# A change to a kernel

A Trainium2 kernel in raw Bass. Each change is traced through the code before it is run; then its result is given, and at the end why.

## The inputs

From the reference program:

~~~python
kernel_name = 'mk_macaron_d1_jaxref_r8_9aa959'
~~~

The reference program's inputs, by name, type and shape:

~~~text
L0_attn_x: float32 [8, 512, 128]
L0_attn_w_q: float32 [128, 128]
L0_attn_w_k: float32 [128, 32]
L0_attn_w_v: float32 [128, 32]
L0_attn_w_o: float32 [128, 128]
L0_ffn_ln1_w: float32 [128]
L0_ffn_ln1_b: float32 [128]
L0_ffn_w_qkv: float32 [128, 384]
L0_ffn_w_proj: float32 [128, 128]
L0_ffn_ln2_w: float32 [128]
L0_ffn_ln2_b: float32 [128]
L0_ffn_gate_w: float32 [128, 8]
L0_ffn_gate_b: float32 [8]
L0_ffn_w1: float32 [8, 128, 512]
L0_ffn_w2: float32 [8, 512, 128]
~~~

## The kernel

This version passes the check below. Parts that the changes do not touch are left out, as marked.

~~~python
from collections import namedtuple
from contextlib import ExitStack
import numpy as np
import concourse.bass as bass
from concourse import mybir
F32 = mybir.dt.float32
F32R = mybir.dt.float32r
U32 = mybir.dt.uint32
ALU = mybir.AluOpType
ACT = mybir.ActivationFunctionType
AX = mybir.AxisListType
P = 128
B, S, D = 8, 512, 128
H, HD = 16, 8
QT = S // P
NT = B * QT
G, J = 4, 4
NG = B * G
KV = 4
E, HID = 8, 512
HT = HID // P
V1 = HD + 1
NBLK = NT + E
# ... lines 24 to 40 left out
REGION = NT * P + P
def wait(eng, sem, value):
    if isinstance(value, int) and value <= 0:
        return
    eng.wait_ge(sem, value)
# ... lines 46 to 48 left out
def cols(tile, start, n):
    return tile[:, bass.ds(start, n)]
# ... lines 51 to 65 left out
def inverse_root(eng, link, c, value, out):
    half, odd = c.root[:, 0:QT], c.root[:, QT:2 * QT]
    link(eng.tensor_scalar(half, value, EPS, None, ALU.add))
    link(eng.tensor_tensor(out, half, c.minus_half[:, :], ALU.pow))
    link(eng.tensor_tensor(odd, out, out, ALU.mult))
    link(eng.tensor_tensor(odd, odd, half, ALU.mult))
    link(eng.tensor_scalar(odd, odd, -0.5, 1.5, ALU.mult, ALU.add))
    link(eng.tensor_tensor(out, out, odd, ALU.mult))
def chain(eng, sem):
    count = [0]
    def link(ins):
        count[0] += 1
        ins.then_inc(sem, 1)
        eng.wait_ge(sem, count[0])
# ... lines 80 to 84 left out
def load_x(sp, c, a, b):
    sp.dma_start(by_token(cols(c.X, b * S, S)), a["x"][b].rearrange("(t p) d -> p t d", p=P)).then_inc(c.x_loaded[b], 16)
def setup(nc, c, a):
    with ExitStack() as ctx:
# ... lines 89 to 104 left out
        def _(pool):
            nc.gpsimd.memset(c.ident[:, :], 0.0)
            nc.gpsimd.memset(c.upper[:, :], 1.0)
            nc.gpsimd.memset(c.minus_half[:, :], -0.5)
            nc.gpsimd.memset(c.ones[:, :], 1.0)
            nc.gpsimd.memset(c.before[:, 0:E], 0.0)
# ... lines 111 to 113 left out
            nc.gpsimd.iota(c.rows[:, :, D].bitcast(U32), pattern=[[P, NT]], base=0, channel_multiplier=1)
            nc.gpsimd.iota(c.empty[:, :, D].bitcast(U32), pattern=[[P, 2 * E]], base=NT * P, channel_multiplier=1)
            nc.gpsimd.affine_select(out=c.ident[:, :], in_=c.ident[:, :], compare_op=ALU.not_equal, fill=1.0,
                                    base=0, pattern=[[-1, P]], channel_multiplier=1)
            nc.gpsimd.affine_select(out=c.upper[:, :], in_=c.upper[:, :], compare_op=ALU.is_gt, fill=0.0,
                                    base=0, pattern=[[1, P]], channel_multiplier=-1)
            nc.gpsimd.iota(c.blocks_i[:, :], pattern=[[1, NBLK]], base=0, channel_multiplier=0)
            nc.gpsimd.iota(c.thresh_i[:, :], pattern=[[P, NT]], base=0, channel_multiplier=0)
# ... lines 122 to 128 left out
        def _(dve):
# ... lines 130 to 134 left out
            nc.vector.tensor_copy(c.down[:, :], c.down_i[:, :])
            nc.vector.tensor_copy(c.first[:, :], c.first_i[:, :])
# ... lines 137 to 144 left out
def later_loads(c, a):
    loads = [(c.w1[:, e * HID:(e + 1) * HID], a["w1"][e]) for e in range(E)]
    loads += [(cols(c.w2, e * HID, HID).rearrange("p (k n) -> p k n", k=HT), a["w2"][e].rearrange("(k p) n -> p k n", p=P))
# ... lines 148 to 158 left out
Turn = namedtuple("Turn", "first end engine done")
CONSUMER = {"max": "dve", "rows": "dve", "out": "dve", "gate": "dve", "z": "act", "q": "act", "qs": "act", "k": "act",
            "ks": "act", "v": "act", "a": "act", "proj": "act", "n": "act", "rank": "act"}
BETWEEN = (((-4, 0),), ((-4, 2), (-3, 0), (-3, 2)), ((-2, 0),), ((-2, 2),))
class Plan:
    def __init__(self, kinds):
        self.kinds = kinds
        self.last = G * len(kinds)
# ... lines 167 to 176 left out
        for n in range(self.last):
            for kt in range(QT):
                if n + AHEAD < self.last:
                    self.put([("max", n + AHEAD, kt, j) for j in range(J)])
                self.group(n, kt)
        for n in range(self.last, self.last + 8):
            self.both(n)
    def ffn(self, b):
        return self.kinds[b]
    def has(self, b):
        return 0 <= b < len(self.kinds)
    def attended(self, n):
        f = len(self.kinds) - 1
        if n == self.last + 1:
            return f
        return (n - 7) // G if n % G == 3 and 0 <= (n - 7) // G < f else None
    def renormed(self, n):
        f = len(self.kinds) - 2
        if n == self.last + 2:
            return f
        g = (n - 9) // G
        return g if n % G == 1 and self.has(g) and g != f and self.ffn(g) else None
    def ranked(self, n):
# ... lines 200 to 209 stand in the diff
            return f
        g = (n - 8) // G
        return g if n % G == 0 and 0 <= g < f and self.ffn(g) else None
    def put(self, names):
        for i, name in enumerate(names):
            width = 1 + (i == len(names) - 1 and len(names) % 2)
            engine = CONSUMER[name[0]]
            first = len(self.release)
            self.done[engine] += width
            self.turns[name] = Turn(first, first + width, engine, self.done[engine])
            self.release += [(engine, self.done[engine])] * width
# ... lines 221 to 223 left out
    def slot(self, n, kt):
        names = []
        r = n % G
        if kt == 0 and self.ranked(n) is not None:
            names += [("rank", self.ranked(n))]
        if self.attended(n) is not None:
            names += [("a" if kt == 0 else "proj", self.attended(n))]
        if self.renormed(n) is not None:
            names += [("n" if kt == 0 else "gate", self.renormed(n))]
        if r == 0 and self.has((n + 8) // G):
            names += [("z" if kt == 0 else "q", (n + 8) // G)]
        if r == 1 and self.has((n + 7) // G) and not self.ffn((n + 7) // G):
            names += [("qs" if kt == 0 else "k", (n + 7) // G)]
        if r == 2 and self.has((n + 6) // G):
            b = (n + 6) // G
            names += [("v" if kt else "k" if self.ffn(b) else "ks", b)]
        return names
    def group(self, n, kt):
        names = []
        if kt == 0 and 1 <= n + 1 < self.last:
            names += [("rows", n + 1)]
        if kt == 2 and 1 <= n <= self.last:
            names += [("out", n - 1)]
        if kt in (0, 2):
            names += self.slot(n, kt)
        self.groups[n, kt] = names
        self.put(names)
    def both(self, n):
        self.group(n, 0)
        self.group(n, 2)
def stream(nc, c, a, label, kinds):
    plan = Plan(kinds)
    turns, last = plan.turns, plan.last
    nb = len(kinds)
    first_ffn = kinds.index(True)
    gathers = label > 0
# ... lines 260 to 266 stand in the diff
        prob = c.work[:, :].rearrange("p (r j n) -> p r j n", r=4, j=J)
        q4, k4 = (v[:, :].rearrange("p (s a n) -> p s a n", s=SLOTS, a=PAIRS) for v in (c.Q, c.K))
        v4 = c.V[:, :].rearrange("p (b k g j e) -> p b k g j e", b=VSLOTS, k=QT, g=G, j=J)
        full, hi, lo = ([v[:, i * S:(i + 1) * S] for i in range(2)] for v in (c.full, c.hi, c.lo))
        def outputs(f):
            return c.rows[:, f % B * QT:(f % B + 1) * QT, 0:D]
        def tokens(tile, b):
            return cols(tile, b % B * S, S)
        def parts(j):
            r = TILE * (j % 2)
            return slice(r, r + TILE)
        def mcol(n, j, qt):
# ... lines 279 to 281 left out
        def released(eng, *name):
            t = turns[name]
            eng.wait_ge(s.freed if t.engine == "dve" else s.evacuated, t.done)
        def stored(eng, i, b):
# ... lines 286 to 288 left out
            wait(eng, s.stored[i], size * (b - 1))
        def store(eng, i, b, done, parts):
            at = b % B * G
            for part in parts:
                for copy in range(2 - i):
                    r = HD * ((2 - i) * part + copy)
                    eng.dma_start((c.q_scratch, c.k_scratch)[i][at:at + G, :, r:r + HD, :].rearrange("g t d n -> (g t) (d n)"),
# ... lines 296 to 303 left out
        def combine_batch(eng, link, done, b):
            n, y, x = outputs(b), by_token(tokens(c.Y, b)), by_token(tokens(c.X, b))
            link(eng.tensor_tensor(n, n, y, ALU.add))
            link(eng.tensor_scalar(n, n, 0.5, None, ALU.mult))
            done(eng.tensor_tensor(x, x, n, ALU.add))
        def norm_batch(eng, link, b, root):
            r, both = c.rstd[:, 0:QT], c.rstd[:, QT:2 * QT]
            mean, var = c.moments[:, 0, :, 0], c.moments[:, 0, :, 1]
            x, y, n = by_token(tokens(c.X, b)), by_token(tokens(c.Y, b)), by_token(c.normed[:, :])
            root(var, r)
            link(eng.tensor_tensor(n, x, each(mean), ALU.subtract))
            if plan.ffn(b):
                link(eng.tensor_tensor(y, n, each(r), ALU.mult))
                link(eng.tensor_tensor(both, r, r, ALU.mult))
                link(eng.tensor_tensor(both, both, var, ALU.mult))
                root(both, r)
                eng.tensor_tensor(n, y, each(r), ALU.mult).then_inc(s.normed, 1)
            else:
                eng.tensor_tensor(n, n, each(r), ALU.mult).then_inc(s.normed, 1)
        def te(x):
            return x.rearrange("p (t e) -> p t e", e=E)
        def inner(x, n):
            return x.rearrange("p (a o) -> p a o", o=1).broadcast_to((P, x.shape[1], n))
        def outer(x, n):
            return x.rearrange("p (o a) -> p o a", o=1).broadcast_to((P, n, x.shape[1]))
        def sum_experts(eng, link, out, x, temp):
            four, two = (temp[:, a:b].rearrange("p (t e) -> p t e", t=QT) for a, b in ((76, 92), (92, 100)))
            link(eng.tensor_tensor(four, te(x)[:, :, 0:4], te(x)[:, :, 4:8], ALU.add))
            link(eng.tensor_tensor(two, four[:, :, 0:2], four[:, :, 2:4], ALU.add))
            link(eng.tensor_tensor(out, two[:, :, 0], two[:, :, 1], ALU.add))
        def prior(t):
            return cols(c.before, t * E, E)
        def count(eng, link, f):
            i = f - first_ffn
            eng.wait_ge(s.onehot, i + 1)
            wait(eng, s.chosen, i)
            onehot = cols(c.onehot, i % 2 * QT * E, QT * E)
            for t in range(QT):
                ins = eng.tensor_tensor(prior(QT * i + t + 1), prior(QT * i + t), onehot[:, t * E:(t + 1) * E], ALU.add)
                if t < QT - 1:
                    link(ins)
            ins.then_inc(s.chosen, 1)
# ... lines 346 to 355 stand in the diff
        def rotate_batch(eng, link, i):
            link(eng.tensor_tensor(full[i], full[i], c.cos[:, :], ALU.mult))
            link(eng.tensor_tensor(c.swap[:, :], c.swap[:, :], c.sin[:, :], ALU.mult))
            eng.tensor_tensor(full[i], full[i], c.swap[:, :], ALU.add).then_inc(s.roped, 1)
        def whole_ready(eng, i, b):
            if plan.ffn(b):
                released(eng, "k" if i else "q", b)
            else:
                eng.wait_ge(s.hi, 2 * b + i + 1)
        def write_tails(eng, half):
            eng.wait_ge(s.tabled, 1)
            for expert in range(half, E, 2):
                row = eng.value_load(c.tail_at[0:1, expert:expert + 1], min_val=0, max_val=E * REGION - P)
                eng.dma_start(c.sorted_x[bass.ds(row, P), :], c.empty[:, expert, :]).then_inc(s.tails, 16)
        @block.sync
        def _(sp):
            def load(n):
# ... lines 373 to 375 left out
                if n == 1 or n % G == 0:
                    stored(sp, 0, n // G + 1)
# ... lines 378 to 380 left out
                if n == 1 or n % G == 0:
                    stored(sp, 1, n // G + 1)
# ... lines 383 to 387 left out
            def rows_of_max(n):
                g = n % SLOTS
                if n:
                    released(sp, "rows", n)
                else:
                    sp.wait_ge(s.first, 2)
# ... lines 394 to 398 left out
            if gathers:
                for b in range(EARLY + 1):
                    load_outputs(sp, c, b, s.gathered[b])
# ... lines 402 to 422 left out
            for n in range(last):
                if n + 1 < last:
                    rows_of_max(n + 1)
                if n + 4 < last:
# ... lines 427 to 432 left out
            for g in range(SLOTS):
                sp.wait_ge(s.max_rows[g], 32 * len(range(g, last, SLOTS)))
# ... lines 435 to 437 left out
            sp.wait_ge(s.tails, 16 * E)
        @block.gpsimd
        def _(pool):
            link = chain(pool, s.links)
            r = c.rstd[:, 0:QT]
            def combine_outputs(b):
                pool.wait_ge(s.gathered[b], 16)
# ... lines 445 to 451 left out
            def norm_again(f):
                i = f - first_ffn
# ... lines 454 to 458 left out
                nc.gpsimd.tensor_tensor(n, n, each(r), ALU.mult).then_inc(s.renormed, 1)
                pool.wait_ge(s.renormed, i + 1)
            def scatter(f):
                i = f - first_ffn
                pool.wait_ge(s.located, i + 1)
                for t in range(QT * i, QT * (i + 1)):
                    nc.gpsimd.indirect_dma_start(
                        c.sorted_x[:, :], bass.IndirectOffsetOnAxis(ap=c.pos[:, t:t + 1], axis=0),
                        c.rows[:, t, :], None).then_inc(s.scattered, 16)
            def rotate(i, b):
                released(pool, "ks" if i else "qs", b)
                rotate_batch(nc.gpsimd, link, i)
            def low_part(i, b):
                whole_ready(pool, i, b)
                stored(pool, i, b)
                nc.gpsimd.tensor_tensor(lo[i].bitcast(F32R), full[i], hi[i], ALU.subtract).then_inc(s.lo[i], 1)
                pool.wait_ge(s.lo[i], b + 1)
                store(pool, i, b, s.stored[i], (0, 1))
            def add(f):
                released(pool, "proj", f)
                res = tokens(c.Y if plan.ffn(f) else c.X, f)
                nc.gpsimd.tensor_tensor(res, res, c.added[:, :], ALU.add).then_inc(s.added, 1)
                pool.wait_ge(s.added, f + 1)
            if label == 0:
                nc.gpsimd.memset(c.K[:, :].bitcast(F32), -1.0).then_inc(c.k_clear, 1)
                nc.gpsimd.memset(c.V[:, :], 1.0).then_inc(c.v_clear, 1)
            if gathers:
                combine_outputs(EARLY)
            for n in range(-4, last + 8):
                k = n % G
                if plan.normed_again(n) is not None:
# ... lines 490 to 506 stand in the diff
                    b = (n + 7) // G
                    if b and plan.has(b) and plan.ffn(b):
                        low_part(0, b)
                    elif b and plan.has(b):
                        rotate(0, b)
                    if gathers and EARLY < (n + 11) // G < B:
                        combine_outputs((n + 11) // G)
                if k == 2:
                    b = (n + 6) // G
                    if b and plan.has(b) and plan.ffn(b):
                        low_part(1, b)
# ... lines 518 to 524 stand in the diff
                    if (n + 9) // G > EARLY and plan.has((n + 9) // G):
                        norm((n + 9) // G)
                if plan.attended(n) is not None:
                    add(plan.attended(n))
            pool.wait_ge(s.scattered, 16 * NT)
        @block.tensor
        def _(pe):
            def bank_for(*name):
                t = turns[name]
                for u in range(t.first, t.end):
                    if u >= RING:
                        engine, done = plan.release[u - RING]
                        pe.wait_ge(s.freed if engine == "dve" else s.evacuated, done)
                return ring[t.first % RING]
            def fill(ins, *name):
                t = turns[name]
                ins.then_inc(s.filled, t.end - t.first)
            def max_score(n, qt, j):
                bank = bank_for("max", n, qt, j)
                fill(nc.tensor.matmul(bank, q4[parts(j), n % SLOTS, j // 2, qt * P:(qt + 1) * P],
                                      k4[parts(j), n % SLOTS, j // 2, :], start=True, stop=True), "max", n, qt, j)
            def turn_max(n):
                pe.wait_ge(s.split, n + 1)
                bank = bank_for("rows", n) if n else outp
# ... lines 549 to 551 left out
                else:
                    ins.then_inc(s.first, 1)
            def score(n, kt, j):
                x = (n * QT + kt) * J + (j ^ 1)
                wait(pe, s.probs, x - EXPS + 1)
                nc.tensor.matmul(scp[x % EXPS][:, :], k4[parts(j), n % SLOTS, j // 2, kt * P:(kt + 1) * P],
                                 q4[parts(j), n % SLOTS, j // 2, :], start=True, stop=True).then_inc(s.scores, 1)
            def weigh(n, kt, half):
                if half == 0:
                    pe.wait_ge(s.probs, (n * QT + kt + 1) * J)
                    if kt == 0:
                        wait(pe, s.out_copied, n)
                    if kt == 0 and n % G == 0:
                        released(pe, "v", n // G)
# ... lines 566 to 571 left out
            def turn_out(n):
                bank = bank_for("out", n)
# ... lines 574 to 577 left out
            def turn_normed(b):
                bank = bank_for("z", b)
# ... lines 580 to 583 left out
            def project(kind, b):
                if kind in ("q", "k"):
                    w = c.wqk if plan.ffn(b) else c.wqk_mid
# ... lines 587 to 589 left out
                bank = bank_for(kind, b)
                released(pe, "z", b)
                fill(nc.tensor.matmul(bank, w[:, i * D:(i + 1) * D], c.zT[:, :], start=True, stop=True), kind, b)
            def project_v(b):
                wv, nv = (c.wv_ffn, D) if plan.ffn(b) else (c.wv, KV * HD)
                bank = bank_for("v", b)
                released(pe, "z", b)
# ... lines 597 to 600 left out
            def turn_attended(f):
                bank = bank_for("a", f)
                released(pe, "out", G * f + G - 1)
# ... lines 604 to 607 left out
            def project_out(f):
                bank = bank_for("proj", f)
                released(pe, "a", f)
                if label == 0 and f == 0:
                    pe.wait_ge(c.late, 16 * c.late_loads)
                weight = c.wproj if plan.ffn(f) else c.wo
                for t in range(QT):
                    ins = nc.tensor.matmul(bank[:, t * P:(t + 1) * P], c.turned[:, t * P:(t + 1) * P], weight[:, :],
                                           start=True, stop=True)
                fill(ins, "proj", f)
            def turn_renormed(f):
                bank = bank_for("n", f)
                pe.wait_ge(s.renormed, f - first_ffn + 1)
                n = outputs(f)
                for t in range(QT):
                    ins = nc.tensor.transpose(bank[:, t * P:(t + 1) * P], n[:, t, :], c.ident[:, :])
                fill(ins, "n", f)
            def gate(f):
                bank = bank_for("gate", f)
                released(pe, "n", f)
# ... lines 628 to 641 stand in the diff
            def group(n, kt):
                for kind, i in plan.groups.get((n, kt), ()):
                    if kind == "rows":
                        turn_max(i)
                    elif kind == "rank":
                        rank(i)
                    elif kind == "out":
                        turn_out(i)
                    elif kind == "z":
                        turn_normed(i)
                    elif kind == "v":
                        project_v(i)
                    elif kind == "a":
                        turn_attended(i)
                    elif kind == "proj":
                        project_out(i)
                    elif kind == "n":
                        turn_renormed(i)
                    elif kind == "gate":
                        gate(i)
# ... lines 662 to 669 left out
            def step(n, kt):
                m = n + AHEAD
                if kt == 0:
                    pe.wait_ge(s.max_rows[n % SLOTS], 32 * (n // SLOTS + 1))
                    if m < last:
                        loaded(m)
                for half in range(2):
                    for i, j in enumerate((2 * half + 1, 2 * half)):
                        if half == 1:
                            score(n, kt, j)
                        if m < last:
# ... lines 681 to 685 left out
                    elif n:
# ... lines 687 to 702 left out
            for n in range(last):
                for kt in range(QT):
                    step(n, kt)
            for half in range(2):
                weigh(last - 1, QT - 1, half)
            for n in range(last, last + 8):
# ... lines 709 to 711 left out
        def _(act):
            def evacuated(ins, *name):
                t = turns[name]
                ins.then_inc(s.evacuated, t.end - t.first)
            def copy_out(n):
# ... lines 717 to 719 left out
                nc.scalar.activation(c.outT[:, :], outp[:, :], ACT.Copy).then_inc(s.out_copied, 1)
            def copy_z(b, bank):
                if b:
                    filled(act, "v", b - 1)
                if plan.ffn(b):
                    ins = nc.scalar.activation(c.zT[:, :], bank, ACT.Identity, bias=c.ln[:, 1:2], scale=c.ln[:, 0:1])
                else:
                    ins = nc.scalar.activation(c.zT[:, :], bank, ACT.Copy)
                evacuated(ins, "z", b)
            def copy_qk(kind, b, bank):
                i = int(kind[0] == "k")
                if len(kind) > 1:
                    wait(act, s.roped, 2 * b + i)
                    evacuated(nc.scalar.activation(c.swap[:, :], bank, ACT.Copy), kind, b)
                    return
                stored(act, i, b)
                ins = nc.scalar.activation(full[i], bank, ACT.Copy)
                if plan.ffn(b):
                    ins = nc.scalar.activation(hi[i].bitcast(F32R), bank, ACT.Copy)
                evacuated(ins, kind, b)
            def high_part(i, b):
                act.wait_ge(s.roped, 2 * b + i + 1)
                nc.scalar.activation(hi[i].bitcast(F32R), full[i], ACT.Copy).then_inc(s.hi, 1)
            def copy_v(b, bank):
                if label == 0 and b == 0:
                    act.wait_ge(c.v_clear, 1)
                v = cols(c.V, b % VSLOTS * VCOLS, VCOLS)
                if plan.ffn(b):
                    ins = nc.scalar.activation(v.rearrange("p (h e) -> p h e", e=V1)[:, :, 0:HD],
                                               bank.rearrange("p (h d) -> p h d", d=HD), ACT.Copy)
                else:
                    h = QT * G
                    ins = nc.scalar.activation(v.rearrange("p (h j e) -> p h j e", h=h, j=J)[:, :, :, 0:HD],
                                               bank[:, 0:h * HD].rearrange("p (h j d) -> p h j d", h=h, j=1)
                                               .broadcast_to((P, h, J, HD)), ACT.Copy)
                evacuated(ins, "v", b)
            def copy_attended(f, bank):
                if f == nb - 1:
                    filled(act, "gate", f - 2)
                elif f:
                    filled(act, "gate" if plan.ffn(f - 1) else "proj", f - 1)
                evacuated(nc.scalar.activation(c.turned[:, :], bank, ACT.Copy), "a", f)
            def copy_added(f, bank):
# ... lines 763 to 771 stand in the diff
                elif f == nb - 1:
                    filled(act, "gate", nb - 2)
                evacuated(nc.scalar.activation(c.turned[:, :], bank, ACT.Identity, bias=c.ln[:, 3:4],
                                               scale=c.ln[:, 2:3]), "n", f)
            def group(n, kt):
                if kt == 0 and n % G == 2 and plan.has((n + 6) // G) and not plan.ffn((n + 6) // G):
                    high_part(0, (n + 6) // G)
                if kt == 0 and n % G == 3 and plan.has((n + 5) // G) and not plan.ffn((n + 5) // G):
                    high_part(1, (n + 5) // G)
                for kind, i in plan.groups.get((n, kt), ()):
                    if CONSUMER[kind] != "act":
                        continue
                    filled(act, kind, i)
                    bank = ring[turns[kind, i].first % RING]
                    if kind == "z":
                        copy_z(i, bank)
                    elif kind == "v":
                        copy_v(i, bank)
                    elif kind == "a":
                        copy_attended(i, bank)
                    elif kind == "proj":
                        copy_added(i, bank)
                    elif kind == "n":
                        copy_renormed(i, bank)
                    elif kind == "rank":
# ... lines 797 to 808 left out
            def roots(b):
                for i in range(1 + plan.ffn(b)):
                    act.wait_ge(s.var_ready, sum(1 + plan.ffn(x) for x in range(b)) + i + 1)
# ... lines 812 to 827 left out
            for n in range(last):
                for kt in range(QT):
                    wait(act, s.pv, QT * n + kt - 3)
# ... lines 831 to 838 left out
            copy_out(last - 1)
            for n in range(last, last + 8):
# ... lines 841 to 844 left out
        def _(dve):
            def freed(ins, *name):
                t = turns[name]
                ins.then_inc(s.freed, t.end - t.first)
            def take_max(n, qt, half):
                j = 2 * half
                u = turns["max", n, qt, j].first
                filled(dve, "max", n, qt, j + 1)
                at = mcol(n, j, qt)
                k = u % RING
                nc.vector.tensor_reduce(c.maxima[:, at:at + 9:8],
                                        c.banks[:, k * S:(k + 2) * S].rearrange("p (m n) -> p m n", m=2),
                                        AX.X, ALU.max).then_inc(s.freed, 2)
            def split_max(n):
                released(dve, "max", n, QT - 1, J - 1)
                whole = cols(c.maxima, 16 * (n % 2), 16).rearrange("p (t m) -> p t m", t=2)
                parts = cols(c.split, 32 * (n % 2), 32).rearrange("p (t i m) -> p t i m", t=2, i=2)
# ... lines 862 to 865 left out
            def copy_rows(n):
                if n >= 2:
                    dve.wait_ge(s.max_rows[(n - 2) % SLOTS], 32 * ((n - 2) // SLOTS + 1))
                if n:
                    bank = ring[turns["rows", n].first % RING]
                    filled(dve, "rows", n)
                else:
                    bank = outp
                    dve.wait_ge(s.first, 1)
                ins = nc.vector.tensor_copy(cols(c.maxT, n % 2 * P, P), bank[0:32, 0:P])
                if n:
                    freed(ins, "rows", n)
                else:
                    ins.then_inc(s.first, 1)
            def normalise(n):
                filled(dve, "out", n)
                turned = ring[turns["out", n].first % RING].rearrange("p (t j r) -> p t j r", t=QT, j=J)
                rec = cols(c.recip, n % 2 * QT * J, QT * J).rearrange("p (t j) -> p t j", t=QT)
                nc.vector.reciprocal(rec, turned[:, :, :, HD]).then_inc(s.recip, 1)
                dve.wait_ge(s.recip, n + 1)
                dst = outputs(n // G).rearrange("p t (g j d) -> p t g j d", g=G, j=J)[:, :, n % G, :, :]
                freed(nc.vector.tensor_tensor(dst, turned[:, :, :, 0:HD],
                                              rec.rearrange("p t (j o) -> p t j o", o=1).broadcast_to((P, QT, J, HD)),
                                              ALU.mult), "out", n)
            def add_gate_bias(f):
                if label == 0 and f == 0:
                    dve.wait_ge(c.late, 16 * c.late_loads)
# ... lines 893 to 903 stand in the diff
                        copy_rows(i)
                    elif kind == "out":
# ... lines 906 to 914 stand in the diff
                            table()
            def statistics(which, src, tiles):
                for t in tiles:
                    ins = nc.vector.bn_stats(c.stats[:, which, t, :], src[:, t * D:(t + 1) * D])
                return ins
            def moments(which, i, ready):
                dve.wait_ge(s.stats[which], i + 1)
                wait(dve, ready, i)
                for t in range(QT):
                    ins = nc.vector.bn_aggr(c.moments[:, which, t, :], c.stats[:, which, t, :])
                ins.then_inc(s.moments[which], 1)
            def before_norm(b, kt):
                x = tokens(c.X, b)
                if kt == 2:
                    if gathers and b < B:
                        wait(dve, s.combined, b - EARLY + 1)
                    elif gathers:
# ... lines 932 to 934 left out
                    wait(dve, s.moments[0], b)
                    statistics(0, x, (0, 1))
                if kt == 3:
                    statistics(0, x, (2, 3)).then_inc(s.stats[0], 1)
                    moments(0, b, s.normed)
            def before_norm_again(f, kt):
                y, i = tokens(c.Y, f), f - first_ffn
                if kt == 0:
                    dve.wait_ge(s.added, f + 1)
                    wait(dve, s.moments[1], i)
                    statistics(1, y, (0, 1))
# ... lines 946 to 965 stand in the diff
                link(nc.vector.tensor_tensor(tail, total, c.first[:, :], ALU.add))
                nc.vector.tensor_copy(c.tail_at[:, :], tail[0:1, :]).then_inc(s.tabled, 1)
                nc.vector.memset(ones8, 1.0)
                link(nc.vector.tensor_tensor(big.rearrange("p (e t) -> p e t", e=E), inner(total, NT),
                                             outer(c.thresh[:, :], E), ALU.is_gt))
                link(nc.vector.tensor_reduce(nblk, big.rearrange("p (e t) -> p e t", e=E), AX.X, ALU.add))
                link(nc.vector.tensor_tensor_scan(ends, ones8, nblk, 0.0, ALU.mult, ALU.add))
                link(nc.vector.tensor_tensor(te(reached), inner(c.blocks[:, :], E), outer(ends, NBLK), ALU.is_ge))
                link(nc.vector.tensor_reduce(owner, te(reached), AX.X, ALU.add))
                link(nc.vector.tensor_tensor(te(whole), te(reached), outer(ends, NBLK), ALU.mult))
                link(nc.vector.tensor_reduce(done, te(whole), AX.X, ALU.max))
                link(nc.vector.tensor_tensor(done, c.blocks[:, :], done, ALU.subtract))
                link(nc.vector.tensor_scalar(done, done, float(P), None, ALU.mult))
                link(nc.vector.scalar_tensor_tensor(out=row, in0=owner, scalar=float(REGION), in1=done, op0=ALU.mult, op1=ALU.add))
                nc.vector.tensor_copy(c.row_at[:, :], row[0:1, :])
                link(nc.vector.tensor_scalar(owner, owner, float(E - 1), float(HID), ALU.min, ALU.mult))
                nc.vector.tensor_copy(c.expert_at[:, :], owner[0:1, :])
            def norms(n, kt):
                if n % G == 2 and plan.has((n + 10) // G):
                    before_norm((n + 10) // G, kt)
                if plan.normed_again(n) is not None:
                    before_norm_again(plan.normed_again(n), kt)
# ... lines 988 to 994 left out
            def rotate_first(i):
                released(dve, "ks" if i else "qs", 0)
# ... lines 997 to 1001 left out
            def root_first(value, out):
                roots[0] += 1
                nc.vector.tensor_scalar(c.root[:, 0:QT], value, EPS, None, ALU.add).then_inc(s.var_ready, 1)
                dve.wait_ge(s.std_ready, roots[0])
                link(nc.vector.reciprocal(out, c.root[:, QT:2 * QT]))
            def early(b):
                if gathers:
                    dve.wait_ge(s.gathered[b], 16)
# ... lines 1010 to 1019 left out
            for i in range(2):
                if not plan.ffn(0):
# ... lines 1022 to 1025 left out
                norms(-2, kt)
            all_maxima(0)
            split_max(0)
            copy_rows(0)
            all_maxima(1)
            split_max(1)
            for n in range(last):
                for kt in range(QT):
                    if n + AHEAD < last:
                        take_max(n + AHEAD, kt, 0)
                        take_max(n + AHEAD, kt, 1)
                        if kt == QT - 1:
# ... lines 1038 to 1047 stand in the diff
        s = sems(ctx, nc, f"e{stage}", "loaded:8 turned uT hidden gelu hidden_turned hT out out_copied stored:8")
        block = ctx.enter_context(nc.Block())
        w = c.work
        x_sb = [w[:, i * W:(i + 1) * W] for i in range(ring)]
        uT = [w[:, 1152 + i * P:1152 + (i + 1) * P] for i in range(2)]
        h_sb = [w[:, 1536 + i * HID:1536 + (i + 1) * HID] for i in range(2)]
        hT = [w[:, 2560 + i * HID:2560 + (i + 1) * HID] for i in range(2)]
        y_sb = [w[:, 3584 + i * D:3584 + (i + 1) * D] for i in range(ring)]
        Tp, hp, hTp, yp = [c.bank[0], c.bank[1]], [c.bank[2], c.bank[3]], [c.bank[4], c.bank[5]], [c.bank[6], c.bank[7]]
        @block.sync
        def _(sp):
            for i in range(NBLK):
                wait(sp, s.stored[i % ring], 16 * (i // ring))
# ... lines 1061 to 1063 left out
        def _(pool):
            for i in range(NBLK):
                pool.wait_ge(s.out_copied, i + 1)
                nc.gpsimd.indirect_dma_start(
                    c.by_token[:, :], bass.IndirectOffsetOnAxis(ap=x_sb[i % ring][:, D:D + 1].bitcast(U32), axis=0),
                    y_sb[i % ring], None).then_inc(s.stored[i % ring], 16)
            for r in range(ring):
                pool.wait_ge(s.stored[r], 16 * NBLK // ring)
        @block.tensor
        def _(pe):
            def expert(i):
                return pe.value_load(c.expert_at[0:1, i:i + 1], min_val=0, max_val=(E - 1) * HID)
            def turn(i):
                pe.wait_ge(s.loaded[i % ring], 16 * (i // ring + 1))
                wait(pe, s.uT, i - 1)
                nc.tensor.transpose(Tp[i % 2][:, 0:P], x_sb[i % ring][:, 0:D], c.ident[:, :]).then_inc(s.turned, 1)
            def hidden(i):
                at = expert(i)
                pe.wait_ge(s.uT, i + 1)
                wait(pe, s.gelu, i - 1)
                nc.tensor.matmul(hp[i % 2][:, :], uT[i % 2], cols(c.w1, at, HID), start=True, stop=True).then_inc(s.hidden, 1)
            def turn_hidden(i):
                pe.wait_ge(s.gelu, i + 1)
                wait(pe, s.hT, i - 1)
# ... lines 1088 to 1090 left out
            def output(i):
                at = expert(i)
                pe.wait_ge(s.hT, i + 1)
                wait(pe, s.out_copied, i - 1)
                for t in range(HT):
                    ins = nc.tensor.matmul(yp[i % 2][:, 0:D], hT[i % 2][:, t * P:(t + 1) * P], cols(c.w2, at + t * D, D),
# ... lines 1097 to 1111 left out
        def _(act):
            def affine(i):
                act.wait_ge(s.turned, i + 1)
                wait(act, s.hidden, i - 1)
                nc.scalar.activation(uT[i % 2], Tp[i % 2][:, 0:P], ACT.Identity, bias=c.ln[:, 3:4],
                                     scale=c.ln[:, 2:3]).then_inc(s.uT, 1)
            def gelu(i):
                act.wait_ge(s.hidden, i + 1)
                wait(act, s.hidden_turned, i - 1)
# ... lines 1121 to 1130 left out
        def _(dve):
            def copy_hidden(i):
                dve.wait_ge(s.hidden_turned, i + 1)
                wait(dve, s.out, i - 1)
                nc.vector.tensor_copy(hT[i % 2], hTp[i % 2][:, :]).then_inc(s.hT, 1)
            def copy_out(i):
                dve.wait_ge(s.out, i + 1)
                wait(dve, s.stored[i % ring], 16 * (i // ring))
# ... lines 1139 to 1144 left out
def finish(nc, c, out):
    with ExitStack() as ctx:
        s = sems(ctx, nc, "fin", "loaded:8 summed combined stored")
# ... lines 1148 to 1153 left out
        def _(dve):
            for b in range(B):
                dve.wait_ge(s.loaded[b], 16)
                n, y, x = c.rows[:, QT * b:QT * (b + 1), 0:D], by_token(cols(c.Y, b * S, S)), by_token(cols(c.X, b * S, S))
                nc.vector.tensor_tensor(n, n, y, ALU.add).then_inc(s.summed, 1)
                dve.wait_ge(s.summed, b + 1)
                nc.vector.scalar_tensor_tensor(out=x, in0=n, scalar=0.5, in1=x, op0=ALU.mult, op1=ALU.add)\
                    .then_inc(s.combined, 1)
        @block.scalar
        def _(act):
            for b in range(B):
                act.wait_ge(s.combined, b + 1)
                act.dma_start(out[b].rearrange("(t p) d -> p t d", p=P), by_token(cols(c.X, b * S, S))).then_inc(s.stored, 16)
            act.wait_ge(s.stored, 16 * B)
def build(nc, a, out):
    with ExitStack() as ctx:
        def sb(name, shape, dt=F32):
            return ctx.enter_context(nc.sbuf_tensor(name, shape, dt))
# ... lines 1172 to 1178 left out
        c.X, c.Y, c.N = sb("X", [P, B * S]), sb("Y", [P, B * S]), sb("N", [P, NT * W])
        c.rows = c.N[:, :].rearrange("p (t w) -> p t w", w=W)
        c.Q, c.K = (sb(n, [P, SLOTS * KSLOT], F32R) for n in ("Q", "K"))
        c.V = sb("V", [P, VSLOTS * VCOLS])
        c.work = sb("work", [P, QT * J * S])
        c.outT = sb("outT", [P, S])
        c.w1, c.w2 = sb("w1", [P, E * HID]), sb("w2", [P, E * HID])
        c.wqk, c.wv_ffn, c.wproj, c.wo = sb("wqk", [P, 2 * D]), sb("wv_ffn", [P, D]), sb("wproj", [P, D]), sb("wo", [P, D])
        c.wqk_mid, c.wqk_rot, c.wv = sb("wqk_mid", [P, 2 * D]), sb("wqk_rot", [P, 2 * D]), sb("wv", [P, KV * HD])
        c.gate_w, c.gate_b, c.ln = sb("gate_w_sb", [P, E]), sb("gate_b_sb", [P, E]), sb("ln", [P, 4])
        c.cos, c.sin = sb("cos_sb", [P, S]), sb("sin_sb", [P, S])
        c.stats, c.moments = sb("stats", [P, 2, QT, 6]), sb("moments", [P, 2, QT, 2])
        c.rstd, c.root, c.minus_half = sb("rstd", [P, 2 * QT]), sb("root", [P, 2 * QT]), sb("minus_half", [P, QT])
        c.normed, c.zT, c.swap, c.turned, c.added = (sb(n, [P, S]) for n in ("normed", "zT", "swap", "turned", "added"))
        c.full, c.hi, c.lo = (sb(n, [P, 2 * S]) for n in ("full", "hi", "lo"))
        c.zero = sb("zero", [P, KSLOT // 8])
        c.ident, c.upper, c.ones = sb("ident", [P, P]), sb("upper", [P, P]), sb("ones", [P, P])
        c.maxima = sb("maxima", [P, 32])
        c.split = sb("split", [P, 64], F32R)
# ... lines 1198 to 1204 stand in the diff
        whole = c.work[:, 0:NBLK + NT + 2 * E].bitcast(U32)
        c.blocks_i, c.thresh_i = whole[:, 0:NBLK], whole[:, NBLK:NBLK + NT]
        c.down_i, c.first_i = (whole[:, NBLK + NT + E * i:NBLK + NT + E * (i + 1)] for i in range(2))
        c.blocks, c.thresh, c.down = sb("blocks", [P, NBLK]), sb("thresh", [P, NT]), sb("down", [P, E])
        c.banks = banks = ctx.enter_context(nc.psum_tensor("banks", [P, 8 * 512], F32))
        c.bank = [banks[:, i * 512:(i + 1) * 512] for i in range(8)]
        c.q_scratch = nc.dram_tensor("q_scratch", [NG, 2, IMAGE, KSLOT], F32).ap()
        c.k_scratch = nc.dram_tensor("k_scratch", [NG, 2, 2 * HD, KSLOT], F32).ap()
        c.sorted_x = nc.dram_tensor("sorted_x", [E * REGION + E * P, W], F32).ap()
        c.by_token = nc.dram_tensor("by_token", [NT * P + 2 * E * P, D], F32).ap()
        setup(nc, c, a)
# ... lines 1216 to 1260 left out
~~~

## The check

Each version is built for the chip and then run in the instruction-level simulator with its race detector on. The run must end, and the outputs must be finite and agree with the reference within bounds. A version can fail by a data race, a semaphore race, a deadlock, NaN or inf, wrong values, a read of memory that it has not written, or a refusal by the build. The simulator fills memory that was never written with NaN and refuses most reads of bytes that still belong to an earlier tile.

## Change 1, to the kernel above

~~~diff
--- before.py
+++ after.py
@@ -200,10 +200,7 @@
         f = len(self.kinds) - 2
         if n == self.last + 3:
             return f
-        if n == self.last + 7:
-            return f + 1
-        g = (n - 11) // G
-        return g if n % G == 3 and 0 <= g < f and self.ffn(g) else None
+        return f + 1 if n == self.last + 7 else None
     def normed_again(self, n):
         f = len(self.kinds) - 1
         if n == self.last + 2:
@@ -260,7 +257,7 @@
     with ExitStack() as ctx:
         s = sems(ctx, nc, f"s{label}", "filled freed evacuated first max_hi split recip max_rows:5 q_loaded:5 k_loaded:5 "
                  "scores probs pv out_copied links dve_links first_stored:2 var_ready std_ready normed renormed stats:2 moments:2 added combined roped hi lo:2 "
-                 "stored:2 gathered:8 onehot chosen located scattered tabled tails")
+                 "stored:2 gathered:8 choices onehot chosen located scattered tabled tails")
         block = ctx.enter_context(nc.Block())
         ring, scp = c.bank[0:RING], c.bank[RING:RING + EXPS]
         outp = c.bank[7]
@@ -346,10 +343,10 @@
             eng.wait_ge(s.chosen, i + 1)
         def locate(eng, link, f, temp):
             i = f - first_ffn
-            released(eng, "rank", f)
+            released(eng, *(("gate", f + 1) if f < nb - 2 else ("rank", f)))
             place, total = temp[:, 40:40 + QT * E], temp[:, 72:72 + QT]
             onehot = cols(c.onehot, i % 2 * QT * E, QT * E)
-            link(eng.tensor_tensor(te(place), te(c.rank[:, 0:QT * E]), outer(c.first[:, :], QT), ALU.add))
+            link(eng.tensor_tensor(te(place), te(cols(c.rank, i % 2 * QT * E, QT * E)), outer(c.first[:, :], QT), ALU.add))
             link(eng.tensor_tensor(place, place, onehot, ALU.mult))
             sum_experts(eng, link, total, place, temp)
             eng.tensor_copy(c.pos[:, QT * i:QT * (i + 1)], total).then_inc(s.located, 1)
@@ -490,17 +487,11 @@
                     norm_again(plan.normed_again(n))
                 if k == 0 and gathers and EARLY < (n + 12) // G < B:
                     load_outputs(pool, c, (n + 12) // G, s.gathered[(n + 12) // G])
-                f = (n - 12) // G
-                if k == 0 and 0 <= f < nb - 2 and plan.ffn(f):
-                    locate(nc.gpsimd, link, f, c.temp[0])
-                    scatter(f)
                 if n == last + 3:
+                    scatter(nb - 3)
                     scatter(nb - 2)
                 if n == last + 7:
                     scatter(nb - 1)
-                f = (n - 10) // G
-                if k == 2 and 0 <= f < nb - 2 and plan.ffn(f):
-                    count(nc.gpsimd, link, f)
                 if k == 1:
                     if n == -3:
                         norm(EARLY)
@@ -518,7 +509,14 @@
                     elif b and plan.has(b):
                         low_part(0, b)
                         rotate(1, b)
+                    f = (n - 14) // G
+                    if 0 <= f < nb - 3 and plan.ffn(f):
+                        locate(nc.gpsimd, link, f, c.temp[0])
+                        scatter(f)
                 if k == 3:
+                    f = (n - 11) // G
+                    if 0 <= f < nb - 2 and plan.ffn(f):
+                        count(nc.gpsimd, link, f)
                     b = (n + 5) // G
                     if b and plan.has(b) and not plan.ffn(b):
                         low_part(1, b)
@@ -628,14 +626,19 @@
                 for t in range(QT):
                     ins = nc.tensor.matmul(bank[:, t * E:(t + 1) * E], c.turned[:, t * P:(t + 1) * P], c.gate_w[:, :],
                                            start=True, stop=True)
+                if first_ffn < f < nb - 1:
+                    ins = ranks(bank[:, QT * E:2 * QT * E], f - 1)
                 fill(ins, "gate", f)
-            def rank(f):
+            def ranks(out, f):
                 i = f - first_ffn
-                bank = bank_for("rank", f)
                 pe.wait_ge(s.chosen, i + 1)
                 n = QT * E
-                nc.tensor.matmul(bank[:, 0:n], c.upper[:, :], cols(c.onehot, i % 2 * n, n), start=True, stop=False)
-                ins = nc.tensor.matmul(bank[:, 0:n], c.ones[:, :], cols(c.before, i * n, n), start=False, stop=True)
+                nc.tensor.matmul(out, c.upper[:, :], cols(c.onehot, i % 2 * n, n), start=True, stop=False)
+                return nc.tensor.matmul(out, c.ones[:, :], cols(c.before, i * n, n), start=False, stop=True)
+            def rank(f):
+                bank = bank_for("rank", f)
+                n = QT * E
+                ins = ranks(bank[:, 0:n], f)
                 if f == nb - 1:
                     ins = nc.tensor.matmul(bank[:, n:n + E], c.ones[:, :], prior(NT), start=True, stop=True)
                 fill(ins, "rank", f)
@@ -763,9 +766,13 @@
                 wait(act, s.added, f)
                 evacuated(nc.scalar.activation(c.added[:, :], bank, ACT.Copy), "proj", f)
             def copy_rank(f, bank):
-                wait(act, s.located, f - first_ffn)
-                n = QT * E + (E if f == nb - 1 else 0)
-                evacuated(nc.scalar.activation(c.rank[:, 0:n], bank[:, 0:n], ACT.Copy), "rank", f)
+                i = f - first_ffn
+                wait(act, s.located, i - 1)
+                n = QT * E
+                ins = nc.scalar.activation(cols(c.rank, i % 2 * n, n), bank[:, 0:n], ACT.Copy)
+                if f == nb - 1:
+                    ins = nc.scalar.activation(c.rank[:, 2 * n:2 * n + E], bank[:, n:n + E], ACT.Copy)
+                evacuated(ins, "rank", f)
             def copy_renormed(f, bank):
                 if f == nb - 2:
                     filled(act, "proj", nb - 1)
@@ -893,11 +900,15 @@
                 filled(dve, "gate", f)
                 i = f - first_ffn
                 bank = ring[turns["gate", f].first % RING]
-                freed(nc.vector.tensor_tensor(
+                ins = nc.vector.tensor_tensor(
                     cols(c.logits, i % 2 * QT * E, QT * E).rearrange("p (t e) -> p t e", t=QT),
                     bank[:, 0:QT * E].rearrange("p (t e) -> p t e", t=QT),
                     c.gate_b[:, :].rearrange("p (o e) -> p o e", o=1).broadcast_to((P, QT, E)),
-                    ALU.add), "gate", f)
+                    ALU.add)
+                if 0 < i and f < nb - 1:
+                    wait(dve, s.located, i - 2)
+                    ins = nc.vector.tensor_copy(cols(c.rank, (i - 1) % 2 * QT * E, QT * E), bank[:, QT * E:2 * QT * E])
+                freed(ins, "gate", f)
             def group(n, kt):
                 for kind, i in plan.groups.get((n, kt), ()):
                     if kind == "rows":
@@ -906,9 +917,12 @@
                         normalise(i)
                     elif kind == "gate":
                         add_gate_bias(i)
-                        choose(i)
                         if i >= nb - 2:
+                            for step in range(5):
+                                choose(i, step)
                             count(nc.vector, link, i)
+                        if i == nb - 2:
+                            locate(nc.vector, link, nb - 3, c.temp[1])
                     elif kind == "rank" and i >= nb - 2:
                         locate(nc.vector, link, i, c.temp[1])
                         if i == nb - 1:
@@ -946,20 +960,32 @@
                 if kt == 1:
                     statistics(1, y, (2, 3)).then_inc(s.stats[1], 1)
                     moments(1, i, s.renormed)
-            def choose(f):
+            def choose(f, step):
                 i = f - first_ffn
-                released(dve, "gate", f)
-                wait(dve, s.located, i - 1)
+                wait(dve, s.choices, 4 * i + step)
                 lg, onehot = cols(c.logits, i % 2 * QT * E, QT * E), cols(c.onehot, i % 2 * QT * E, QT * E)
                 top, best, mask = c.temp[1][:, 0:QT], c.temp[1][:, QT:2 * QT], c.temp[1][:, 8:8 + QT * E]
-                link(nc.vector.tensor_reduce(top, te(lg), AX.X, ALU.max))
-                link(nc.vector.tensor_tensor(te(mask), te(lg), inner(top, E), ALU.is_equal))
-                link(nc.vector.tensor_tensor(te(mask), te(mask), outer(c.down[:, :], QT), ALU.mult))
-                link(nc.vector.tensor_reduce(best, te(mask), AX.X, ALU.max))
-                nc.vector.tensor_tensor(te(onehot), te(mask), inner(best, E), ALU.is_equal).then_inc(s.onehot, 1)
+                if step == 0:
+                    released(dve, "gate", f)
+                    wait(dve, s.onehot, i)
+                    nc.vector.tensor_reduce(top, te(lg), AX.X, ALU.max).then_inc(s.choices, 1)
+                elif step == 1:
+                    nc.vector.tensor_tensor(te(mask), te(lg), inner(top, E), ALU.is_equal).then_inc(s.choices, 1)
+                elif step == 2:
+                    nc.vector.tensor_tensor(te(mask), te(mask), outer(c.down[:, :], QT), ALU.mult).then_inc(s.choices, 1)
+                elif step == 3:
+                    nc.vector.tensor_reduce(best, te(mask), AX.X, ALU.max).then_inc(s.choices, 1)
+                else:
+                    wait(dve, s.located, i - 1)
+                    nc.vector.tensor_tensor(te(onehot), te(mask), inner(best, E), ALU.is_equal).then_inc(s.onehot, 1)
+            def choices(n, kt):
+                f, at = (n - 9) // G, QT * (n - 9) + kt
+                step = {3: 0, 4: 1, 5: 2, 8: 3, 9: 4}.get(at - QT * G * f)
+                if step is not None and 0 <= f < nb - 2 and plan.ffn(f):
+                    choose(f, step)
             def table():
                 w = c.work
-                total, big = c.rank[:, QT * E:QT * E + E], w[:, 0:E * NT]
+                total, big = c.rank[:, 2 * QT * E:2 * QT * E + E], w[:, 0:E * NT]
                 reached, whole = w[:, 512:512 + NBLK * E], w[:, 1024:1024 + NBLK * E]
                 nblk, ends, ones8, tail = (w[:, 1536 + E * i:1536 + E * (i + 1)] for i in range(4))
                 owner, done, row = (w[:, 1600 + NBLK * i:1600 + NBLK * (i + 1)] for i in range(3))
@@ -1038,10 +1064,12 @@
                             split_max(n + AHEAD)
                     group(n, kt)
                     norms(n, kt)
+                    choices(n, kt)
             for n in range(last, last + 8):
                 for kt in range(QT):
                     group(n, kt)
                     norms(n, kt)
+                    choices(n, kt)
 def experts(nc, c, stage):
     with ExitStack() as ctx:
         ring = 8
@@ -1198,7 +1226,7 @@
         c.maxT = sb("maxT", [32, 2 * P], F32R)
         c.warm = sb("warm", [P, 1])
         c.recip = sb("recip", [P, 2 * QT * J])
-        c.logits, c.onehot, c.rank = sb("logits", [P, 2 * QT * E]), sb("onehot", [P, 2 * QT * E]), sb("rank", [P, QT * E + E])
+        c.logits, c.onehot, c.rank = sb("logits", [P, 2 * QT * E]), sb("onehot", [P, 2 * QT * E]), sb("rank", [P, 2 * QT * E + E])
         c.before, c.empty, c.temp = sb("before", [P, (NT + 1) * E]), sb("empty", [P, 2 * E, W]), [sb(f"temp{i}", [P, 100]) for i in range(2)]
         c.pos, c.expert_at, c.row_at = sb("pos", [P, NT], U32), sb("expert_at", [1, NBLK], U32), sb("row_at", [1, NBLK], U32)
         c.tail_at, c.first = sb("tail_at", [1, E], U32), sb("first", [P, E])
~~~

### Trace

**Step 1. The hunks in order.**
1. `ranked`: only `last+3` (batch nb-2) and `last+7` (batch nb-1) remain.
2. New semaphore `choices`.
3. `locate`: waits on gate(f+1) for f < nb-2, and reads `c.rank` slot i%2.
4. Pool: locate/scatter at k==0 and count at k==2 go; `scatter(nb-3)` is added at last+3.
5. Pool: locate/scatter(f) at n=4f+14 for f < nb-3; count(f) at n=4f+11 for f < nb-2.
6. PE: gate(f) also runs `ranks(f-1)` into columns 32:64 of the gate bank.
7. `copy_rank`: two slots, with the total at column 64.
8. `add_gate_bias`: copies the rank of f-1 into `c.rank`.
9. DVE group: five choose steps, count, and locate(nb-3) at gate(nb-2).
10. `choose` is split into steps chained on `choices`; `table` takes its total at 64.
11. `choices(n, kt)` calls in both loops.
12. `c.rank` grows from 40 to 72 columns, 128 bytes per partition.

**Step 2. Plan and ring.** Does dropping most "rank" turns break the pairing that `take_max` needs (`c.banks[:, k * S:(k + 2) * S]`)? `put` pads an odd list by `width = 1 + (... len(names) % 2)`, so every put still consumes an even number of units. `fill`, `freed` and `evacuated` use `t.end - t.first`. Is a missing turn still looked up? `locate` takes ("rank", f) only for f ≥ nb-2, which are exactly the two turns kept.

**Step 3. Gate bank on PE.** gate(f) writes columns 0:32 with start=True; `ranks` writes 32:64 with start=True, then start=False. The PSUM page says the first flag clears bits over the whole bank but leaves data, and that later accumulation adds where the bit is set. Gate products are single matmuls, so nothing of theirs accumulates afterwards. The second rank matmul finds bits 32:64 set by the first and adds. `fill(ins, ...)` sits on the last matmul, and PE matmuls complete in program order, so DVE reads only after both parts.

**Step 4. Who has written the rank inputs?** `pe.wait_ge(s.chosen, i + 1)` with i for f-1 needs count(f-1), on Pool at n=4(f-1)+11=4f+7. gate(f) is at n=4f+9, kt 2. `c.before` columns i*32 onwards come from earlier counts and count i (for i=0, the first 8 columns from the memset in setup), so they are covered. For f=nb-2 the gate is at last+2 and count(nb-3) at n=last-1. The conditions `first_ffn < f < nb - 1` and `0 < i and f < nb - 1` agree, so DVE never copies unwritten columns.

**Step 5. Choose schedule by hand.** Take first_ffn=0, f=0: gate(0) is at n=9, kt 2. Offsets: n=9 kt 3 → step 0; n=10 kt 0, kt 1 → steps 1, 2; n=11 kt 0 → step 3 (8), kt 1 → step 4 (9). Waits on `choices` for i=0: 0, 1, 2, 3, 4, with four increments. For i=1: 4, 5, 6, 7, 8. Each equals the count of earlier increments, so each step sees its predecessor complete. Step 4 increments `onehot`, and the next step 0 has `wait(dve, s.onehot, i)`, so top and mask are not overwritten early. f=nb-3 finishes at last-1, kt 1, before the batch nb-2 steps at last+2.

Is `logits` complete at step 0? The increment is on the later `tensor_copy`, after the add on the same queue. The PSUM page gives VectorE's queue as strict FIFO, and the vector page says the next held op starts only after the pipe empties and that one intervening DVE op removes staleness. Here the copy intervenes and its completion is waited on by `released(dve, "gate", f)`.

**Step 6. Two-slot buffers.** `onehot` slot i%2: step 4 waits `located` ≥ i-1, so locate(i-2) has finished. That locate itself waited on gate of i-1, whose fill followed `ranks(i-2)`, which followed count(i-2). All three readers are done.
`c.rank` slot (i-1)%2 in `add_gate_bias`: the previous reader is locate(i-3), and `wait(dve, s.located, i - 2)` covers indices 0..i-3. In `copy_rank`, slot i%2 was last read by locate(i-2), covered by `wait(act, s.located, i - 1)`. The ACT write for nb-1 shares the slot of nb-3, and that wait includes locate(nb-3) on DVE.
Locate's reads: the writer is the DVE copy, whose `freed` is waited on. For nb-2 and nb-1 the writer is ACT, through `evacuated`.

**Step 7. Semaphores with two incrementing engines.** `located`: Pool for f ≤ nb-4, then DVE for nb-3, nb-2 and nb-1. Could DVE's locate(nb-3) overtake Pool's locate(nb-4)? Before it, choose(nb-2, 4) waits `located` ≥ (nb-2-first)-1, which counts nb-4. The increments are ordered. `chosen`: DVE's count(nb-2) has `wait(eng, s.chosen, i)`, which includes Pool's count(nb-3). It holds as well.

**Step 8. Cycles.** Pool count(f) at n=4f+11 needs DVE at n=4f+11, kt 1. What does DVE need from Pool by then? Step 4 needs locate(f-2), Pool n=4f+6. before_norm at 4f+10 needs norm(f+4), Pool n=4f+7. Both are earlier. What follows count in that Pool turn is norm(f+5), whose z is at 4f+12, and add(f+1), whose proj is at PE 4f+11 kt 2; neither is needed by DVE before kt 1. The low_part(1, b) after it is for a non-ffn b=f+4; `i = f - first_ffn` with `c.pos` of NT columns indicates ffn batches stand last. ACT's `roots` pairs with `root_first` on DVE; its calling lines are left out.
Pool locate(f) at 4f+14 waits for gate(f+1), at 4f+13 kt 2. PE's wait in gate(f) is met two turns earlier. Tail: DVE at last+2 needs locate(nb-4) (Pool last-2) and count(nb-3) (Pool last-1); Pool scatter(nb-3) at last+3 waits for DVE at last+2. rank(nb-2) at last+3 follows DVE's count at last+2. No cycle appears.

**Step 9. Scratch and totals.** choose uses temp[1] columns 0:40, while locate uses 40:100, so they are disjoint. Pool's locate is on temp[0] and linked. The table total: ACT writes 64:72 from bank 32:40 for nb-1, and `table()` runs after locate(nb-1), which waited for that evacuation. Scatters: f ≤ nb-4, then nb-3, nb-2, nb-1; every tile once, matching `16 * NT`. `c.rows` of an ffn batch is not rewritten in the extra turns, since f+8 would exceed the stream.

**Step 10. Legality.** The new copies read one PSUM operand and write fp32 SBUF on DVE or ACT; Pool touches no PSUM. One extra semaphore brings the stream to about 61, below the 256 on the core, of which some are reserved. SBUF growth is 128 bytes.

**Step 11. Weighing.** No fault was followed to an end. The riskiest new access is the DVE rank copy shared with Pool's locate, closed by `wait(dve, s.located, i - 2)` and `released(eng, ("gate", f + 1))`. Remaining doubt lies in left-out lines around the ACT and Pool schedules. The forecast is that the version passes.

Verdict before the run: it passes the check (chance of passing: 85 in 100).

### Result

The version passed the check. It also gave the right result on a Trainium2 chip.

## Why change 1 passed

A near version failed with a semaphore race:

~~~text
SemaphoreRace: Pool (I-1250) waits for semaphore $172 s0_located0 >= 6, which can be met by DVE (I-8027) (incremented it to 6) and also by Pool (I-1247) (incremented it to 7): on hardware the wait may pass after either.
~~~

From that version to this one:

~~~diff
--- before.py
+++ after.py
@@ -489,5 +489,4 @@
                     load_outputs(pool, c, (n + 12) // G, s.gathered[(n + 12) // G])
                 if n == last + 3:
-                    locate(nc.gpsimd, link, nb - 3, c.temp[0])
                     scatter(nb - 3)
                     scatter(nb - 2)
@@ -923,4 +922,6 @@
                                 choose(i, step)
                             count(nc.vector, link, i)
+                        if i == nb - 2:
+                            locate(nc.vector, link, nb - 3, c.temp[1])
                     elif kind == "rank" and i >= nb - 2:
                         locate(nc.vector, link, i, c.temp[1])
~~~

The weakest place is `located`, which two engines increment. Batches up to nb-4 are counted by Pool, the last three by DVE, and every wait is a bare count that presumes batch order.

The first handover is held by `wait(dve, s.located, i - 1)` in step 4 of `choose`. For nb-2, index 6, it demands 5, so Pool's increments for indices 0 to 4 (nb-4 is 4) are in before DVE locates anything. DVE then runs `locate(nb-3)` and `locate(nb-2)` in program order on its own FIFO queue, giving 6 and 7.

The near version kept `locate(nb-3)` on Pool at last+3. The wait for 5 does not cover index 5, and `copy_rank` for nb-2 also waits only for 5, so DVE's `locate(nb-2)` could count first. The message shows this: DVE (I-8027) makes 6, Pool (I-1247) makes 7, and the Pool wait for 6, which the counts place in `scatter(nb-3)`, can be met by either. The line `locate(nb-3)` on DVE removes that pair.

The deciding rule, which the message shows broken, is that an increment which a wait does not count, but which can meet it in place of a counted one, must be ordered after that wait or after the increments that the wait counts. The orders come from the code, and FIFO order from a skill page. The near version on a chip: not run.

The trace in hindsight. Step 7 decided it: it asked whether DVE's `locate(nb-3)` could overtake Pool's `locate(nb-4)` and closed that with the wait for 5 of `located`. It listed nb-3 and nb-2 both under DVE, but left unsaid that this is what orders their two increments, an order that the near version lacked.

Step 5 is false in one detail: "the increment is on the later `tensor_copy`". For its own example f=0, and for nb-1, the guard `0 < i and f < nb - 1` skips the copy and the add carries the increment. `released(dve, "gate", f)` still waits for it.

Step 8 inferred that ffn batches stand last and left the `roots` calls unseen. The pass settles that doubt for the check, and the chip run gave the right result.

To carry over. When work that increments a counting semaphore is split between two engines, check at each handover, for each wait that counts the first engine's last increment but not the second's next, that the second's next is ordered after that wait or after the increments that it counts. Adjacent batches left on different engines without such an order can meet each other's threshold.
